# A change to a kernel

A Trainium2 kernel in Tile for eight cores. Each change is traced through the code before it is run; then its result is given, and at the end why.

## The inputs

From the reference program:

~~~python
kernel_name = 'mk_prb_d1_jaxref_r8_91c94c'
~~~

The reference program's inputs, by name, type and shape, before any split over the cores:

~~~text
L0_attn_x: bfloat16 [8, 512, 128]
L0_attn_Wq: bfloat16 [128, 512]
L0_attn_Wk: bfloat16 [128, 512]
L0_attn_Wv: bfloat16 [128, 512]
L0_attn_Wa: bfloat16 [128, 512]
L0_attn_ba: bfloat16 [512]
L0_attn_Wo: bfloat16 [512, 128]
L0_attn_gamma: bfloat16 [128]
L0_attn_beta: bfloat16 [128]
L0_ffn_Wqkv: bfloat16 [6, 128, 3072]
L0_ffn_q_scale: bfloat16 [6, 64]
L0_ffn_k_scale: bfloat16 [6, 64]
L0_ffn_Wo: bfloat16 [6, 1024, 128]
L0_ffn_ln_g: bfloat16 [6, 128]
L0_ffn_ln_b: bfloat16 [6, 128]
L0_ffn_W1: bfloat16 [6, 128, 682]
L0_ffn_b1: bfloat16 [6, 682]
L0_ffn_W2: bfloat16 [6, 341, 128]
L0_ffn_b2: bfloat16 [6, 128]
~~~

## The kernel

This version passes the check below. Lines that stand in the diff are not repeated here, as marked.

~~~python
import numpy as np
import ml_dtypes
from concourse import mybir
import concourse.bass as bass
F32 = mybir.dt.float32
BF = mybir.dt.bfloat16
ALU = mybir.AluOpType
ACT = mybir.ActivationFunctionType
# ... lines 9 to 15 stand in the diff
    return {"L0_attn_x": (("core_a", "core_b", "hbm"), None, None)}
def _consts():
    P = np.arange(128)
    cols = {}
    parts = []
    n = 0
    def put(name, arr):
        nonlocal n
        a = np.zeros((128, arr.shape[1]), np.float32)
        a[: arr.shape[0]] = arr
        cols[name] = (n, arr.shape[1])
        parts.append(a)
        n += arr.shape[1]
# ... lines 29 to 44 stand in the diff
    i4[32, :32] = 1
    put("i4", i4)
    i = np.arange(32)[:, None]
    j = np.arange(64)[None, :]
    band = np.where((i <= j) & (j <= i + 32), 0.0, NEG)
    m1 = np.zeros((33, 2, 64))
    m1[:32, 0] = band
    m1[:32, 1] = band
    m1[32, 0, :32] = NEG
    put("m1", m1.reshape(33, 128))
    put("m1z", m1[:32].reshape(32, 128))
    half = np.arange(0, 64, 2).astype(np.float64)
    inv = 1.0 / 10000.0 ** (half / 64)
    t = np.arange(512)
    ang = t[None, :] * inv[:, None]
    sc = ((half + 25.6) / 89.6)[:, None] ** ((t - 256) / 16.0)[None, :]
    cs, sn = np.cos(ang), np.sin(ang)
    base = np.stack([cs * sc, sn * sc, cs / sc, sn / sc], 1)
    put("base", np.tile(base, (4, 1, 1)).reshape(128, 2048))
    tt = np.arange(128)
    M = np.zeros((128, 9, 128))
    T0, T1 = tt[:, None], tt[None, :]
    for li, h in enumerate([1, 2, 4, 8, 16, 32, 64]):
        same = (T0 // h) == (T1 // h)
        odd = ((T1 // h) % 2) == 1
        M[:, li] = same & np.where(odd, T0 <= T1, T0 > T1)
    M[:, 7] = T0 <= T1
    M[:, 8] = T0 > T1
    put("M", M.reshape(128, 1152))
    mk = np.zeros((128, 6, 32))
    s = np.arange(32)[:, None]
    u = np.arange(32)[None, :]
    for li, h in enumerate([0, 1, 2, 4, 8, 16]):
        m = (s == u) if h == 0 else (((s // h) % 2 == 0) & (u // h == s // h + 1))
        mk[:, li] = np.tile(m, (4, 1))
    put("mk", mk.reshape(128, 192))
    nk = np.zeros((128, 128))
    nk[:64, :64] = 1
    nk[64:, 64:] = 1
    put("nk", nk)
    o1 = np.zeros((128, 256))
    o1[0] = 1
    put("ones", o1)
    return np.concatenate(parts, 1).astype(bf), cols
def kernel(tc, ins, outs):
    nc = tc.nc
    V, S, G, T = nc.vector, nc.scalar, nc.gpsimd, nc.tensor
    out = outs[0]
    carr, cc = _consts()
    cdram = nc.inline_tensor(carr, name="kconsts")
    idf = nc.inline_tensor(np.eye(128, dtype=np.float32), name="kident")
    x_in = ins["L0_attn_x"]
    pools = [
        tc.sbuf_pool(name="cst", bufs=1),
        tc.sbuf_pool(name="wt", bufs=1),
        tc.sbuf_pool(name="wk", bufs=2),
        tc.sbuf_pool(name="gl", bufs=1),
        tc.psum_pool(name="ps", bufs=1),
    ]
    cst, wt, wk, gl, pp = [p.__enter__() for p in pools]
    def sm(name, dt=F32):
        return pp.tile([128, 512 if dt == F32 else 1024], dt, name=name, tag="p", bufs=8)
    mm = T.matmul
    xtok = cst.tile([128, 4, 128], BF, name="xtok")
    nc.sync.dma_start(out=xtok[:], in_=x_in[0].rearrange("(a p) c -> p a c", p=128))
    ncol = carr.shape[1]
    call = cst.tile([128, ncol], BF, name="call")
    c1 = cc["base"][0]
    c2 = cc["M"][0]
    nc.sync.dma_start(out=call[:, 0:c1], in_=cdram[:, 0:c1])
    wqkv, wqk, wo, w1, w2 = [], [], [], [], []
    Wq, Wo_, W1_, W2_, B1_ = (ins["L0_ffn_" + k] for k in ("Wqkv", "Wo", "W1", "W2", "b1"))
    vecs = cst.tile([56, 128], BF, name="vecs")
    G.memset(vecs[:], 0.0)
    qks = cst.tile([12, 64], BF, name="qks")
    gvec = cst.tile([2, 128], BF, name="gvec")
    def load_layer(l):
        a = wt.tile([128, 2048], BF, name="wst", tag="wst", bufs=1)
        nc.sync.dma_start(out=a[:], in_=Wq[l][:, 0:2048])
        av = wt.tile([128, 1024], BF, name="wvv", tag="wvv", bufs=2)
        nc.sync.dma_start(out=av[:], in_=Wq[l][:, 2048:3072])
        o = wt.tile([128, 8, 128], BF, name="wo", tag="wo", bufs=2)
        nc.sync.dma_start(out=o[:], in_=Wo_[l].rearrange("(k p) c -> p k c", p=128))
        u = wt.tile([128, 2, 384], BF, name="w1", tag="w1", bufs=2)
        G.memset(u[:, :, 341:384], 0.0)
        nc.sync.dma_start(out=u[:, :, 0:341], in_=W1_[l].rearrange("c (x n) -> c x n", x=2))
        d = wt.tile([128, 3, 128], BF, name="w2", tag="w2", bufs=2)
        G.memset(d[64:128, 2, :], 0.0)
        nc.sync.dma_start(out=d[:, 0:2, :], in_=W2_[l][0:256].rearrange("(k p) c -> p k c", p=128))
        nc.sync.dma_start(out=d[0:85, 2, :], in_=W2_[l][256:341])
        qk = wt.tile([128, 8, 2, 4, 32], BF, name="wqk", tag="wqk", bufs=2)
        for s_ in range(2):
            for x in range(2):
                G.tensor_copy(qk[:, 4 * s_ : 4 * s_ + 4, x], a[:, 1024 * s_ : 1024 * s_ + 1024].rearrange("c (g a x d) -> c x g a d", g=4, a=4, x=2)[:, x])
        wqk.append(qk)
        wqkv.append(av)
        wo.append(o)
        w1.append(u)
        w2.append(d)
    load_layer(0)
    nc.sync.dma_start(out=call[:, c1:c2], in_=cdram[:, c1:c2])
    nc.sync.dma_start(out=qks[0:6, :], in_=ins["L0_ffn_q_scale"][:, :])
    nc.sync.dma_start(out=qks[6:12, :], in_=ins["L0_ffn_k_scale"][:, :])
    nc.sync.dma_start(out=vecs[0:6, :], in_=ins["L0_ffn_ln_g"][:, :])
    nc.sync.dma_start(out=vecs[6:12, :], in_=ins["L0_ffn_ln_b"][:, :])
    nc.sync.dma_start(out=vecs[12:18, :], in_=ins["L0_ffn_b2"][:, :])
    nc.sync.dma_start(out=vecs[18:19, :], in_=ins["L0_attn_gamma"][:].unsqueeze(0))
    nc.sync.dma_start(out=vecs[19:20, :], in_=ins["L0_attn_beta"][:].unsqueeze(0))
    for x in range(2):
        r0 = 20 + 18 * x
        nc.sync.dma_start(out=vecs[r0 : r0 + 12, :], in_=B1_[:, 341 * x : 341 * x + 256].rearrange("l (m p) -> l m p", p=128))
        nc.sync.dma_start(out=vecs[r0 + 12 : r0 + 18, 0:85], in_=B1_[:, 341 * x + 256 : 341 * x + 341])
    gW = {}
    for k in ("Wq", "Wk", "Wv", "Wa"):
        gW[k] = wt.tile([128, 512], BF, name="g" + k)
        nc.sync.dma_start(out=gW[k][:], in_=ins["L0_attn_" + k][:, :])
    gWo = wt.tile([128, 4, 128], BF, name="gWo")
    nc.sync.dma_start(out=gWo[:], in_=ins["L0_attn_Wo"][:].rearrange("(k p) c -> p k c", p=128))
    ba = cst.tile([128, 512], BF, name="ba")
    G.memset(ba[:], 0.0)
    nc.sync.dma_start(out=ba[0:1, :], in_=ins["L0_attn_ba"][:].unsqueeze(0))
    nc.sync.dma_start(out=call[:, c2:ncol], in_=cdram[:, c2:ncol])
    identf = cst.tile([128, 128], F32, name="identf")
    nc.sync.dma_start(out=identf[:], in_=idf[:, :])
    load_layer(1)
    def K(name, rows=128):
# ... lines 171 to 178 stand in the diff
    base = K("base").rearrange("p (s t) -> p s t", s=4)
    Mx = K("M").rearrange("p (l t) -> p l t", l=9)
    mk = K("mk").rearrange("p (l t) -> p l t", l=6)
    nk = K("nk")
    ones = K("ones")
    eps = cst.tile([128, 1], F32, name="eps")
# ... lines 185 to 197 stand in the diff
    V.tensor_copy(colv[:], pv[:, 0:56])
    pq = sm("pq")
    qkr = cst.tile([12, 2, 4, 32], BF, name="qkr")
    V.tensor_copy(qkr[:], qks[:].rearrange("l (x d) -> l x d", x=2).unsqueeze(2).to_broadcast([12, 2, 4, 32]))
    for x in range(2):
        mm(pq[:, 12 * x : 12 * x + 12], qkr[:, x].rearrange("l a d -> l (a d)"), ident[0:12, 0:12], start=True, stop=True)
    qkv_s = cst.tile([128, 2, 12], F32, name="qkv_s")
    V.tensor_copy(qkv_s[:], pq[:, 0:24].rearrange("p (x l) -> p x l", x=2))
    nqs = cst.tile([128, 2, 12], F32, name="nqs")
    V.tensor_scalar(nqs[:], qkv_s[:], -1.0, None, op0=ALU.mult)
    S.preload_act_table_set("natural_log_exp_and_others")
    last = [None]
    nosync = mybir.DependencyInfo(mybir.DependencyClass.NoSync, mybir.DependencyReason.DATA)
    def act(*a, **k):
        ins_ = S.activation(*a, **k)
        if last[0] is not None:
            tc.add_manual_dep(ins_.ins, last[0].ins.name, nosync, reason="act set")
        since.append(ins_)
        return ins_
    since = []
    def act_gelu(parts):
        before = list(since)
        gs = [act(o, i_, ACT.Gelu, bias=b_) for o, i_, b_ in parts]
        for g_ in gs:
            for e_ in before:
                tc.add_manual_dep(g_.ins, e_.ins.name, nosync, reason="act set")
        p_ = S.preload_act_table_set("natural_log_exp_and_others")
        for g_ in gs:
            tc.add_manual_dep(p_.ins, g_.ins.name, nosync, reason="act set")
        last[0] = p_
        since.clear()
    def ln_core(src, n, o32, nm):
        cen = sm("cen_" + nm)
        mm(cen[:, 0:n], cenM, src, start=True, stop=True)
        sq = wk.tile([128, n], BF, name="lnsq", tag=f"lnsq{n}", bufs=(1 if n > 256 else 2))
        S.activation(sq[:], cen[:, 0:n], ACT.Square)
        va = cen[:, 256 : 256 + n]
        mm(va, meanM, sq[:], start=True, stop=True)
        lv = wk.tile([128, n], F32, name="lnlv", tag=f"lnlv{n}", bufs=(1 if n > 256 else 2))
        act(lv[:], va, ACT.Ln, bias=eps[:])
        rs = wk.tile([128, n], F32, name="lnrs", tag=f"lnrs{n}", bufs=(1 if n > 256 else 2))
        act(rs[:], lv[:], ACT.Exp, scale=-0.5)
        V.tensor_mul(o32, cen[:, 0:n], rs[:])
    xp = sm("xp", BF)
    for a in range(4):
        T.transpose(xp[:, 128 * a : 128 * a + 128], xtok[:, a, :], ident)
    xT = cst.tile([128, 512], BF, name="xT")
    S.activation(xT[:], xp[:, 0:512], ACT.Copy)
    xn = cst.tile([128, 512], F32, name="xn")
    for c in range(2):
        ln_core(xT[:, C * c : C * c + C], C, xn[:, C * c : C * c + C], "x0")
    def tables(l):
        tabs = []
        for s in range(2):
            tb = wk.tile([128, 2, 2, 512], BF, name=f"tab{s}", tag=f"tab{s}", bufs=1)
            ci = 6 * s + l
            for x in range(2):
                V.tensor_scalar(tb[:, 0, x, :], base[:, 2 * s, :], qkv_s[:, x, ci : ci + 1], None, op0=ALU.mult)
                src = (qkv_s if x == 0 else nqs)[:, x, ci : ci + 1]
                V.tensor_scalar(tb[:, 1, x, :], base[:, 2 * s + 1, :], src, None, op0=ALU.mult)
            tabs.append(tb)
        return tabs
    def first_xs(c):
        xs = wk.tile([128, 290], BF, name="xs", tag=f"xs{c}")
        src = xn[:, C * c : C * c + C]
# ... lines 263 to 268 stand in the diff
            G.memset(xs[:, 0:32], 0.0)
            G.memset(xs[64:128, 32:33], 0.0)
# ... lines 271 to 436 stand in the diff
        else:
            G.tensor_copy(x2[64:128, 0:1], x2prev[64:128, C : C + 1])
        xh = wk.tile([128, C], BF, name="xh", tag=f"xh{c}", bufs=1)
        ln_core(x2[:, 0:C], C, xh[:], "f")
        yield 2.0
        xf = wk.tile([128, C], BF, name="xf", tag=f"xf{c}", bufs=1)
        V.tensor_scalar(xf[:], xh[:], colv[:, l : l + 1], colv[:, 6 + l : 7 + l], op0=ALU.mult, op1=ALU.add)
        hb = [sm("hp") for _ in range(3)]
        slot = {(1, 0): (0, 0), (1, 1): (0, C), (1, 2): (1, 0), (0, 0): (1, C), (0, 1): (2, 0), (0, 2): (2, C)}
        hp = {}
        for y in (1, 0):
            for m in range(3):
                i_, o = slot[y, m]
                hp[y, m] = hb[i_][:, o : o + C]
                mm(hp[y, m], w1[l][:, y, 128 * m : 128 * m + 128], xf[:], start=True, stop=True)
        def b1c(y, m):
            i_ = 20 + 18 * y + (2 * l + m if m < 2 else 12 + l)
            return colv[:, i_ : i_ + 1]
        yield 3.0
        ge = wk.tile([128, 3, C], BF, name="ge", tag=f"ge{c}", bufs=1)
        act_gelu([(ge[:, m], hp[1, m], b1c(1, m)) for m in range(3)])
        ac = wk.tile([128, 3, C], BF, name="ac", tag=f"ac{c}", bufs=1)
        for m in range(3):
            V.scalar_tensor_tensor(ac[:, m], hp[0, m], b1c(0, m), ge[:, m], op0=ALU.add, op1=ALU.mult)
        yp = sm("y2p")
        for m in range(3):
            mm(yp[:, 0:C], w2[l][:, m, :], ac[:, m, :], start=(m == 0), stop=(m == 2))
        b2 = colv[:, 12 + l : 13 + l]
        xs = None
        if l < NL - 1:
            xs = wk.tile([128, 290], BF, name="xs", tag=f"xs{c}")
            V.scalar_tensor_tensor(xs[0:64, 32 : 32 + C], yp[0:64, 0:C], b2[0:64], x1[0:64], op0=ALU.add, op1=ALU.add)
            V.scalar_tensor_tensor(xs[64:128, 33 : 33 + C], yp[64:128, 0:C], b2[64:128], x1[64:128], op0=ALU.add, op1=ALU.add)
        xo = wk.tile([128, C], F32, name="xo", tag=f"xo{c}", bufs=2)
        V.scalar_tensor_tensor(xo[:], yp[:, 0:C], b2, x1[:], op0=ALU.add, op1=ALU.add)
        res["xs", c], res["xo", c] = xs, xo
        yield 2.0
    basef = cst.tile([128, 512], F32, name="basef")
    def gla():
        xg1 = gl.tile([128, 512], BF, name="xg1")
        V.tensor_copy(xg1[:], xn[:])
        xg2 = gl.tile([128, 512], BF, name="xg2")
        for c in range(2):
            ln_core(xg1[:, C * c : C * c + C], C, xg2[:, C * c : C * c + C], "g")
        xg = gl.tile([128, 512], BF, name="xg")
        V.tensor_scalar(xg[:], xg2[:], colv[:, 18:19], colv[:, 19:20], op0=ALU.mult, op1=ALU.add)
        G.tensor_add(basef[:], xn[:], xT[:])
        for P in range(4):
            yield from gla_pair(P, xg)
    def flat(t_):
        return t_.rearrange("p a t -> p (a t)")
    def gla_pair(P, xg):
        ps = slice(128 * P, 128 * P + 128)
        qT = gl.tile([128, 512], BF, name="qT")
        kr = gl.tile([128, 512], BF, name="kr")
        for nm, dst in (("Wq", qT), ("Wk", kr)):
            b = sm("gqk")
            mm(b[:], gW[nm][:, ps], xg[:], start=True, stop=True)
            S.activation(dst[:], b[:], ACT.Copy)
        yield 1
        ksq = gl.tile([128, 512], BF, name="ksq")
        G.tensor_mul(ksq[:], kr[:], kr[:])
        n2 = sm("gn2")
        mm(n2[:], nk[:], ksq[:], start=True, stop=True)
        n3 = gl.tile([128, 512], F32, name="n3")
        V.tensor_scalar(n3[:], n2[:], 1e-24, None, op0=ALU.max)
        act(n3[:], n3[:], ACT.Ln)
        act(n3[:], n3[:], ACT.Exp, scale=-0.5)
        kT = gl.tile([128, 512], BF, name="kT")
        G.tensor_mul(kT[:], n3[:], kr[:])
        yield 1
        vt = gl.tile([128, 4, 128], BF, name="vt")
        la = gl.tile([128, 512], F32, name="la")
        b = sm("gv")
        for c in range(4):
            mm(b[:, 128 * c : 128 * c + 128], xg[:, 128 * c : 128 * c + 128], gW["Wv"][:, ps], start=True, stop=True)
        S.activation(vt[:].rearrange("p c t -> p (c t)"), b[:], ACT.Copy)
        z = sm("gz")
        for c in range(4):
            mm(z[:, 128 * c : 128 * c + 128], xg[:, 128 * c : 128 * c + 128], gW["Wa"][:, ps], start=True, stop=False)
            mm(z[:, 128 * c : 128 * c + 128], ones[:, 0:128], ba[:, ps], start=False, stop=True)
        az = gl.tile([128, 512], F32, name="az")
        act(az[:], z[:], ACT.Abs)
        act(az[:], az[:], ACT.Exp, scale=-1.0)
        act(az[:], az[:], ACT.Ln, bias=one1[:])
        V.scalar_tensor_tensor(la[:], z[:], 0.0, az[:], op0=ALU.min, op1=ALU.subtract)
        yield 1
        lhi = gl.tile([128, 512], BF, name="lhi")
        G.tensor_copy(lhi[:], la[:])
        llo = gl.tile([128, 512], BF, name="llo")
        G.tensor_sub(llo[:], la[:], lhi[:])
        af = gl.tile([128, 4, 2, 128], BF, name="af")
        G.memset(af[:].rearrange("p c r t -> p (c r t)"), 0.0)
        def expo(li, dst):
            b = sm("gG")
            for c in range(4):
                cs = slice(128 * c, 128 * c + 128)
                mm(b[:, cs], lhi[:, cs], Mx[:, li, :], start=True, stop=False)
                mm(b[:, cs], llo[:, cs], Mx[:, li, :], start=False, stop=True)
            act(dst[:], b[:], ACT.Exp)
            return b
        acc = gl.tile([128, 2, 4, 32], BF, name="acc")
        def gram(a_, b_, off, sz, step):
            gg_ = [sm("gram"), sm("gram")]
            for c in range(4):
                for b in range(128 // step):
                    for par in range(2):
                        rs_ = slice(64 * par, 64 * par + 64)
                        t0 = 128 * c + step * b
                        pb = step * b if step < 128 else 0
                        mm(gg_[par][pb : pb + sz, sz * c : sz * c + sz], a_[rs_, t0 : t0 + sz], b_[rs_, t0 + off : t0 + off + sz], start=True, stop=True, tile_position=(64 * par, pb))
            return gg_
        def maskmul(dst, gg_, mi):
            for par in range(2):
                V.tensor_mul(dst[:, par], gg_[par][:, 0:128].rearrange("p (n t) -> p n t", t=32), mk[:, mi, :].unsqueeze(1).to_broadcast([128, 4, 32]))
        maskmul(acc[:], gram(kT, qT, 0, 32, 32), 0)
        for li, h in enumerate([1, 2, 4, 8, 16, 32, 64]):
            E_ = gl.tile([128, 512], BF, name="E_", bufs=2)
            expo(li, E_)
            QK = gl.tile([128, 512], BF, name="QK", bufs=2)
            for half_, src in ((0, kT), (1, qT)):
                vsl = lambda t_: t_[:].rearrange("p (n r h) -> p n r h", r=2, h=h)[:, :, half_, :]
                V.tensor_mul(vsl(QK), vsl(E_), vsl(src))
            yield 1
            if h <= 16:
                tmp = gl.tile([128, 2, 4, 32], BF, name="gtmp", bufs=2)
                maskmul(tmp[:], gram(QK, QK, 0, 32, 32), li + 1)
                G.tensor_add(acc[:], acc[:], tmp[:])
            else:
                gg_ = gram(QK, QK, h, h, 2 * h)
                for u in range(64 // h):
                    r0 = 2 * h * u
                    for par in range(2):
                        S.activation(af[r0 : r0 + h, :, par, r0 + h : r0 + 2 * h], gg_[par][r0 : r0 + h, 0 : 4 * h].rearrange("p (n t) -> p n t", t=h), ACT.Copy)
        yield 1
        for b in range(4):
            rs_ = slice(32 * b, 32 * b + 32)
            G.tensor_copy(af[rs_, :, :, 32 * b : 32 * b + 32].rearrange("p c r t -> p r c t"), acc[rs_])
        at = gl.tile([128, 4], F32, name="at")
        E2 = gl.tile([128, 512], BF, name="E_", bufs=2)
        b = expo(7, E2)
        act(at[:], b[:].rearrange("p (c t) -> p c t", c=4)[:, :, 127], ACT.Exp)
        Qp = gl.tile([128, 512], BF, name="Qp", tag="ksq")
        V.tensor_mul(Qp[:], qT[:], E2[:])
        E3 = gl.tile([128, 512], BF, name="E_", bufs=2)
        expo(8, E3)
        Ks = gl.tile([128, 512], BF, name="Ks", tag="kr")
        V.tensor_mul(Ks[:], kT[:], E3[:])
        yield 1
        kst = gl.tile([128, 3, 128], BF, name="kst")
        kb = sm("kstp", BF)
        for c in range(3):
            T.transpose(kb[:, 128 * c : 128 * c + 128], Ks[:, 128 * c : 128 * c + 128], ident)
        S.activation(kst[:].rearrange("p c t -> p (c t)"), kb[:, 0:384], ACT.Copy)
        Sp = None
        Sb = [None]
        kv = sm("kv")
        for c in range(3):
            for par in range(2):
                mm(kv[64 * par : 64 * par + 64, 64 * c : 64 * c + 64], kst[:, c, 64 * par : 64 * par + 64], vt[:, c, 64 * par : 64 * par + 64], start=True, stop=True)
        for c in range(3):
            kvv = kv[:, 64 * c : 64 * c + 64]
            Sn = gl.tile([128, 64], F32, name="Sn", bufs=2)
            if c == 0:
                V.tensor_copy(Sn[:], kvv)
            else:
                V.scalar_tensor_tensor(Sn[:], Sp[:], at[:, c : c + 1], kvv, op0=ALU.mult, op1=ALU.add)
            sb_ = gl.tile([128, 64], BF, name=f"Sb{c}")
            G.tensor_copy(sb_[:], Sn[:])
            Sb.append(sb_)
            Sp = Sn
        yield 1
        oT = gl.tile([128, 512], BF, name="oT")
        o_ = sm("go")
        for c in range(4):
            for par in range(2):
                rs_ = slice(64 * par, 64 * par + 64)
                mm(o_[rs_, 128 * c : 128 * c + 128], vt[:, c, 64 * par : 64 * par + 64], af[:, c, par, :], start=True, stop=(c == 0))
                if c:
                    mm(o_[rs_, 128 * c : 128 * c + 128], Sb[c][rs_, :], Qp[rs_, 128 * c : 128 * c + 128], start=False, stop=True)
        S.activation(oT[:], o_[:], ACT.Copy)
        y = sm("gy")
        mm(y[:], gWo[:, P, :], oT[:], start=True, stop=True)
        V.tensor_add(basef[:], basef[:], y[:])
    xss = [first_xs(0), first_xs(1)]
    tabd = {}
    def stream(c):
        xs, xr = xss[c], xn[:, C * c : C * c + C]
        for l in range(NL):
            if c == 0:
                tabd[l] = tables(l)
                if 0 < l < NL - 1:
                    load_layer(l + 1)
# ... lines 630 to 636 stand in the diff
            xs, xr = res["xs", c], res["xo", c][:]
    res, hist = {}, {}
    streams = [[0.0, 0, stream(0), 1.0], [24.0, 1, stream(1), 1.0], [30.0, 2, gla(), 4.5]]
    while streams:
        cur = min(streams)
        try:
            cur[0] += next(cur[2]) * cur[3]
        except StopIteration:
            streams.remove(cur)
    xres = [res["xo", 0][:], res["xo", 1][:]]
    mine = cst.tile([128, 4, 128], BF, name="mine")
    fo = sm("fo")
    fs = basef
    for c in range(2):
        V.tensor_add(fs[:, C * c : C * c + C], basef[:, C * c : C * c + C], xres[c])
# ... lines 652 to 662 stand in the diff
        p.__exit__(None, None, None)
~~~

## The check

Each version is built for the chip and then run in the instruction-level simulator with its race detector on. The run must end, and the outputs must be finite and agree with the reference within bounds. A version can fail by a data race, a semaphore race, a deadlock, NaN or inf, wrong values, a read of memory that it has not written, or a refusal by the build. The simulator fills memory that was never written with NaN and refuses most reads of bytes that still belong to an earlier tile. Tile gives a tile its slot at its first write; tiles of one tag take their slots in the order in which the code first writes them, while other ready work may be reordered; a deadlock over slots is found when the kernel is built. The race detector takes semaphore waits and drains, with what follows from them, as order. Queue order serves between TensorE's matmuls and transposes, except in the row-tile case below; on another engine it does not order a compute instruction's write after an earlier compute instruction's read, whatever the distance. It also counts as data races, when nothing orders them, two engines on one PSUM bank and 32-partition quadrant, reads included; two matmuls from different row tiles of one tiling mode into one bank and quadrant; and two Pool instructions in which different Q7 cores both read or both write the same 16 partitions, the cores being counted from each operand's start partition. A wait on an engine's compute instruction covers its earlier compute instructions. Most reads of SBUF or PSUM bytes last written under another tensor's name are refused, padding included.

## Change 1, to the kernel above

~~~diff
--- before.py
+++ after.py
@@ -9,7 +9,8 @@
 AX = mybir.AxisListType
 NEG = -1e30
 NL = 6
-ACTB = 2
+ACTB = 1
+SUBLAG = 5.0
 C = 256
 bf = ml_dtypes.bfloat16
 def input_shard_spec():
@@ -29,16 +30,15 @@
     put("ident", np.eye(128))
     put("cen", np.eye(128) - 1.0 / 128)
     put("mean", np.full((128, 128), 1.0 / 128))
-    nq = np.zeros((128, 4, 128))
-    for p in P:
+    nq = np.zeros((128, 8, 128))
+    sel = np.zeros((64, 8, 128))
+    for s in range(2):
         for g in range(4):
-            nq[p, g, 4 * g + p // 32] = 1
-    put("nq", nq.reshape(128, 512))
-    sel = np.zeros((16, 4, 128))
-    for g in range(4):
-        for a in range(4):
-            sel[4 * g + a, g, 32 * a : 32 * a + 32] = 1
-    put("sel", sel.reshape(16, 512))
+            for p in P:
+                nq[p, 4 * s + g, 32 * s + 4 * g + p // 32] = 1
+                sel[32 * s + 4 * g + p // 32, 4 * s + g, p] = 1
+    put("nq", nq.reshape(128, 1024))
+    put("sel", sel.reshape(64, 1024))
     i4 = np.zeros((33, 128))
     for w in range(4):
         i4[:32, 32 * w : 32 * w + 32] = np.eye(32)
@@ -171,8 +171,8 @@
         o, w = cc[name]
         return call[0:rows, o : o + w]
     ident, cenM, meanM = K("ident"), K("cen"), K("mean")
-    nq = K("nq").rearrange("p (g m) -> p g m", g=4)
-    sel = K("sel").rearrange("p (g m) -> p g m", g=4)
+    nq = K("nq").rearrange("p (g m) -> p g m", g=8)
+    sel = K("sel").rearrange("p (g m) -> p g m", g=8)
     i4 = K("i4")
     m1 = K("m1").rearrange("p (t j) -> p t j", t=2)
     m1z = K("m1z").rearrange("p (t j) -> p t j", t=2)
@@ -185,13 +185,10 @@
     G.memset(eps[:], 1e-5)
     one1 = cst.tile([128, 1], F32, name="one1")
     G.memset(one1[:], 1.0)
-    vws = []
-    for c in range(2):
-        vw = cst.tile([128, 8, 512], BF, name=f"vw{c}")
-        if c == 0:
-            G.memset(vw[0:32, 0, :], 0.0)
-            G.memset(vw[64:96, 0, :], 0.0)
-        vws.append(vw)
+    vwt = cst.tile([128, 16, 512], BF, name="vwt")
+    G.memset(vwt[0:32, 0, :], 0.0)
+    G.memset(vwt[64:96, 0, :], 0.0)
+    vws = [vwt[:, 4 * i : 4 * i + 4, :] for i in range(4)]
     pv = sm("pv")
     mm(pv[:, 0:56], vecs[:], ident[0:56, 0:56], start=True, stop=True)
     colv = cst.tile([128, 56], F32, name="colv")
@@ -263,6 +260,7 @@
         V.tensor_copy(xs[0:64, 32 : 32 + C], src[0:64])
         V.tensor_copy(xs[64:128, 33 : 33 + C], src[64:128])
         return xs
+    QU = G
     def halo_xs(c, xs, prev):
         if c == 0:
             G.memset(xs[:, 0:33], 0.0) if False else None
@@ -271,166 +269,156 @@
         else:
             G.tensor_copy(xs[:, 0:32], prev[:, 256:288])
             G.tensor_copy(xs[64:128, 32:33], prev[64:128, 288:289])
-    def attn(l, c, xs, xres, tabs, res):
-        cur = xs[:, 32 : 32 + C]
-        tsl = slice(C * c, C * c + C)
-        Rq = wk.tile([128, 4, 2, C], BF, name="Rq", tag=f"Rq{c}", bufs=1)
-        Rk = wk.tile([128, 4, 2, 32 + C], BF, name="Rk", tag=f"Rk{c}", bufs=1)
-        hist["Rk", l, c] = Rk
-        if c == 0:
-            G.memset(Rk[:, :, :, 0:32], 0.0)
-        else:
-            G.tensor_copy(Rk[:, :, :, 0:32], hist["Rk", l, 0][:, :, :, C : C + 32])
-        def proj(s, gg, raw):
-            for g2 in range(2):
-                g = 2 * gg + g2
+    H = 128
+    def attn(l, i, xs, tabs, yp):
+        c, hf = i // 2, i % 2
+        cur = xs[:, 32 + H * hf : 32 + H * hf + H]
+        tsl = slice(H * i, H * i + H)
+        Rq = wk.tile([128, 4, 2, H], BF, name="Rq", tag=f"Rq{i}", bufs=1)
+        Rk = wk.tile([128, 4, 2, 32 + H], BF, name="Rk", tag=f"Rk{i}", bufs=1)
+        Kd = Rk[:, :, :, 32:]
+        def proj(s_, raw):
+            for gg in range(2):
                 pb = sm("qkp")
-                wv = wqk[l][:, 4 * s + g].rearrange("c x a d -> c x (a d)")
+                for g2 in range(2):
+                    wv = wqk[l][:, 4 * s_ + 2 * gg + g2].rearrange("c x a d -> c x (a d)")
+                    for x in range(2):
+                        o = (2 * g2 + x) * H
+                        mm(pb[:, o : o + H], wv[:, x], cur, start=True, stop=True)
+                S.activation(raw[:, 2 * gg : 2 * gg + 2].rearrange("p g x t -> p (g x t)"), pb[:], ACT.Copy)
+        def squares(s_, raw, np_, eng):
+            sq = wk.tile([128, 4, 2, H], BF, name=f"sq{s_}", tag=f"sq{s_}", bufs=2)
+            eng.tensor_mul(sq[:], raw[:], raw[:])
+            return sq
+        def sqmm(s_, sq, np_, first, last_):
+            for g in range(4):
                 for x in range(2):
-                    mm(pb[:, C * x : C * x + C], wv[:, x], cur, start=True, stop=True)
-                S.activation(raw[:, g].rearrange("p x t -> p (x t)"), pb[:], ACT.Copy)
-        def rot(s, gg, raw, dst, eng):
-            gsl = slice(2 * gg, 2 * gg + 2)
-            tb = tabs[s]
-            t1 = wk.tile([128, 2, 2, C], BF, name="t1", tag="t1", bufs=3)
-            V.tensor_mul(t1[:], raw[:, gsl], tb[:, 0, :, tsl].unsqueeze(1).to_broadcast([128, 2, 2, C]))
-            uu = wk.tile([128, 2, 2, C], BF, name="uu", tag="uu", bufs=3)
-            eng.tensor_mul(uu[:], raw[:, gsl], tb[:, 1, :, tsl].unsqueeze(1).to_broadcast([128, 2, 2, C]))
-            V.tensor_add(dst[:, gsl, 0], t1[:, :, 0], uu[:, :, 1])
-            V.tensor_add(dst[:, gsl, 1], t1[:, :, 1], uu[:, :, 0])
-        def norm(s, np_):
-            nn = wk.tile([128, C], F32, name="nn", tag=f"nn{c}", bufs=1)
-            V.tensor_scalar(nn[:], np_[:, 0:C], 1e-24, None, op0=ALU.max)
-            act(nn[:], nn[:], ACT.Ln)
-            rr = wk.tile([128, C], BF, name="rr", tag=f"rr{s}{c}", bufs=1)
-            act(rr[:], nn[:], ACT.Exp, scale=-0.5)
-            return rr
-        def bcmul(rr, gg, dst):
-            gsl = slice(2 * gg, 2 * gg + 2)
-            bc = wk.tile([128, 2, C], BF, name="bc", tag="bc", bufs=2)
-            bp = sm("bcp")
-            for g2 in range(2):
-                mm(bp[:, C * g2 : C * g2 + C], sel[:, 2 * gg + g2, :], rr[:], start=True, stop=True)
-            S.activation(bc[:].rearrange("p g t -> p (g t)"), bp[:], ACT.Copy)
-            V.tensor_mul(dst[:, gsl], dst[:, gsl], bc[:].unsqueeze(2).to_broadcast([128, 2, 2, C]))
-        def squares(s, gg, raw, np_, eng):
-            sq = wk.tile([128, 2, 2, C], BF, name=f"sq{s}", tag=f"sq{s}", bufs=2)
-            eng.tensor_mul(sq[:], raw[:, 2 * gg : 2 * gg + 2], raw[:, 2 * gg : 2 * gg + 2])
-            for g2 in range(2):
-                g = 2 * gg + g2
-                for x in range(2):
-                    mm(np_[:, 0:C], nq[:, g, :], sq[:, g2, x, :], start=(g == 0 and x == 0), stop=(g == 3 and x == 1))
-        Kd = Rk[:, :, :, 32:]
-        rq = wk.tile([128, 4, 2, C], BF, name="raw0", tag=f"raw0{c}", bufs=1)
-        rk = wk.tile([128, 4, 2, C], BF, name="raw1", tag=f"raw1{c}", bufs=1)
-        for gg in range(2):
-            proj(0, gg, rq)
-        npq = sm("npq")
-        yield 1.6
-        for gg in range(2):
-            proj(1, gg, rk)
-            squares(0, gg, rq, npq, G)
-        yield 2.0
-        npk = sm("npk")
-        for gg in range(2):
-            squares(1, gg, rk, npk, V)
-            rot(0, gg, rq, Rq[:], V)
-            yield 2.0
-        rrk = norm(1, npk)
-        for gg in range(2):
-            rot(1, gg, rk, Kd, V)
-            yield 2.0
-        rrq = norm(0, npq)
-        vt_ = wk.tile([128, 2, 1024], BF, name="vtok", tag=f"vtok{c}", bufs=1)
-        hist["vt", l, c] = vt_
+                    mm(np_[:, 0:H], nq[:, 4 * s_ + g, :], sq[:, g, x, :], start=(first and g == 0 and x == 0), stop=(last_ and g == 3 and x == 1))
+        def rot(s_, raw, dst, eng):
+            tb = tabs[s_]
+            t1 = wk.tile([128, 4, 2, H], BF, name="t1", tag="t1", bufs=3)
+            uu = wk.tile([128, 4, 2, H], BF, name="uu", tag="uu", bufs=3)
+            eng.tensor_mul(uu[:], raw[:], tb[:, 1, :, tsl].unsqueeze(1).to_broadcast([128, 4, 2, H]))
+            V.tensor_mul(t1[:], raw[:], tb[:, 0, :, tsl].unsqueeze(1).to_broadcast([128, 4, 2, H]))
+            V.tensor_add(dst[:, :, 0], t1[:, :, 0], uu[:, :, 1])
+            V.tensor_add(dst[:, :, 1], t1[:, :, 1], uu[:, :, 0])
+        rq = wk.tile([128, 4, 2, H], BF, name="raw0", tag=f"raw0{i}", bufs=1)
+        rk = wk.tile([128, 4, 2, H], BF, name="raw1", tag=f"raw1{i}", bufs=1)
+        np_ = sm("np")
+        proj(0, rq)
+        sq0 = squares(0, rq, np_, G)
+        yield 1.2
+        proj(1, rk)
+        sq1 = squares(1, rk, np_, V)
+        sqmm(1, sq1, np_, True, False)
+        yield 1.2
+        rot(1, rk, Kd, V)
+        sqmm(0, sq0, np_, False, True)
+        yield 1.5
+        nn = wk.tile([128, H], F32, name="nn", tag=f"nn{i}", bufs=1)
+        V.tensor_scalar(nn[:], np_[:, 0:H], 1e-24, None, op0=ALU.max)
+        act(nn[:], nn[:], ACT.Ln)
+        rr = wk.tile([128, H], BF, name="rr", tag=f"rr{i}", bufs=1)
+        act(rr[:], nn[:], ACT.Exp, scale=-0.5)
+        rot(0, rq, Rq, QU)
+        vt_ = wk.tile([128, 1024], BF, name="vtok", tag=f"vtok{i}", bufs=1)
         Wv = wqkv[l].rearrange("c (k par d) -> c par k d", par=2, d=64)
-        for tt in range(2):
-            for par in range(2):
-                vp = sm("vp")
-                mm(vp[:], xs[:, 32 + 128 * tt : 160 + 128 * tt], Wv[:, par], start=True, stop=True)
-                S.activation(vt_[:, tt, 512 * par : 512 * par + 512], vp[:], ACT.Copy)
-        vw = vws[c]
+        for par in range(2):
+            vp = sm("vp")
+            mm(vp[:], cur, Wv[:, par], start=True, stop=True)
+            S.activation(vt_[:, 512 * par : 512 * par + 512], vp[:], ACT.Copy)
+        vw = vws[i]
         for par in range(2):
             ds_ = slice(512 * par, 512 * par + 512)
             for wm in range(4):
-                src = vt_[32 * wm : 32 * wm + 32, :, ds_]
-                p0 = 64 * par + 32
-                nc.sync.dma_start(out=vw[p0 : p0 + 32, wm : wm + 5 : 4, :], in_=src)
+                src = vt_[32 * wm : 32 * wm + 32, ds_]
                 p0 = 64 * par
+                nc.sync.dma_start(out=vw[p0 + 32 : p0 + 64, wm, :], in_=src)
                 if wm < 3:
-                    nc.sync.dma_start(out=vw[p0 : p0 + 32, wm + 1 : wm + 6 : 4, :], in_=src)
-                else:
-                    nc.sync.dma_start(out=vw[p0 : p0 + 32, 4, :], in_=src[:, 0])
-                    if c == 1:
-                        nc.sync.dma_start(out=vw[p0 : p0 + 32, 0, :], in_=hist["vt", l, 0][96:128, 1, ds_])
-        for gg in range(2):
-            bcmul(rrk, gg, Kd)
-            bcmul(rrq, gg, Rq[:])
-            yield 2.5
-        ngm = wk.tile([128, 4, 2, 4], F32, name="ngm", tag=f"ngm{c}", bufs=1)
-        Pn = wk.tile([128, 2, 2, 64, 8], BF, name="Pn", tag=f"raw1{c}", bufs=1)
-        m1c = (m1 if c == 0 else m1z)
+                    nc.sync.dma_start(out=vw[p0 : p0 + 32, wm + 1, :], in_=src)
+            if i:
+                nc.sync.dma_start(out=vw[p0 : p0 + 32, 0, :], in_=hist["vt", l, i - 1][96:128, ds_])
+        hist["vt", l, i] = vt_
+        yield 1.5
+        for s_, dst in ((1, Kd), (0, Rq)):
+            bc = wk.tile([128, 4, H], BF, name="bc", tag="bc", bufs=2)
+            bp = sm("bcp")
+            for g in range(4):
+                mm(bp[:, H * g : H * g + H], sel[:, 4 * s_ + g, :], rr[:], start=True, stop=True)
+            S.activation(bc[:].rearrange("p g t -> p (g t)"), bp[:], ACT.Copy)
+            V.tensor_mul(dst[:, :, :, 0:H], dst[:, :, :, 0:H], bc[:].unsqueeze(2).to_broadcast([128, 4, 2, H]))
+        if i == 0:
+            G.memset(Rk[:, :, :, 0:32], 0.0)
+        else:
+            G.tensor_copy(Rk[:, :, :, 0:32], hist["Rk", l, i - 1][:, :, :, H : H + 32])
+        hist["Rk", l, i] = Rk
+        yield 2.0
+        ngm = wk.tile([128, 2, 2, 4], F32, name="ngm", tag=f"ngm{i}", bufs=1)
+        Pn = wk.tile([128, 2, 64, 8], BF, name="Pn", tag=f"raw1{i}", bufs=1)
+        m1c = (m1 if i == 0 else m1z)[:, 0]
+        sps = [sm("s1"), sm("s1")]
+        for par in range(2):
+            mm(sps[par][:].rearrange("p (h j) -> p h j", j=64), i4, m1c.unsqueeze(1).to_broadcast([128, 8, 64]), start=True, stop=False)
         for a in range(4):
-            sp = sm("s1")
-            spv = sp[:].rearrange("p (t g j) -> p t g j", t=2, g=4)
-            mm(spv, i4, m1c.unsqueeze(2).to_broadcast([128, 2, 4, 64]), start=True, stop=False)
+            ap, par = a // 2, a % 2
             rs_ = slice(32 * a, 32 * a + 32)
-            for tt in range(2):
-                for g in range(4):
-                    for x in range(2):
-                        for w in range(4):
-                            q0 = 128 * tt + 32 * w
-                            o = 256 * tt + 64 * g
-                            mm(sp[32 * w : 32 * w + 32, o : o + 64], Rq[rs_, g, x, q0 : q0 + 32], Rk[rs_, g, x, q0 : q0 + 64], start=False, stop=(x == 1 and tt == 1 and g == 3),
-                               tile_position=(32 * a, 32 * w))
-            V.tensor_reduce(ngm[:, a], spv, axis=AX.X, op=ALU.max, negate=(a < ACTB))
-            if a < ACTB:
-                V.tensor_scalar(ngm[:, a], ngm[:, a], 8.0, None, op0=ALU.mult)
-                for tt in range(2):
+            for g in range(4):
+                o = 256 * ap + 64 * g
+                for x in range(2):
+                    for w in range(4):
+                        q0 = 32 * w
+                        mm(sps[par][32 * w : 32 * w + 32, o : o + 64], Rq[rs_, g, x, q0 : q0 + 32], Rk[rs_, g, x, q0 : q0 + 64], start=False, stop=(x == 1 and ap == 1 and g == 3),
+                           tile_position=(32 * a, 32 * w))
+        yield 2.0
+        for par in range(2):
+            spv = sps[par][:].rearrange("p (t g j) -> p t g j", t=2, g=4)
+            V.tensor_reduce(ngm[:, par], spv, axis=AX.X, op=ALU.max, negate=(par < ACTB))
+            if par < ACTB:
+                V.tensor_scalar(ngm[:, par], ngm[:, par], 8.0, None, op0=ALU.mult)
+                for ap in range(2):
                     for g in range(4):
-                        act(Pn[:, tt, a % 2, :, a // 2 + 2 * g], spv[:, tt, g], ACT.Exp, scale=8.0, bias=ngm[:, a, tt, g : g + 1])
+                        act(Pn[:, par, :, ap + 2 * g], spv[:, ap, g], ACT.Exp, scale=8.0, bias=ngm[:, par, ap, g : g + 1])
             else:
-                td = wk.tile([128, 2, 4, 64], F32, name="td", tag="td", bufs=2)
-                V.tensor_tensor(td[:], spv, ngm[:, a].unsqueeze(3).to_broadcast([128, 2, 4, 64]), op=ALU.subtract)
-                act(Pn[:, :, a % 2, :, a // 2 : 8 : 2].rearrange("p t j g -> p t g j"), td[:], ACT.Exp, scale=8.0)
-            yield 2.0
-        pt = wk.tile([128, 8, C], BF, name="pt", tag=f"pt{c}", bufs=1)
-        for tt in range(2):
-            hs = wk.tile([128, 2, 32, 8], BF, name="hs", tag=f"hs{c}", bufs=1)
-            V.tensor_add(hs[:], Pn[:, tt, :, 0:32], Pn[:, tt, :, 32:64])
-            den = wk.tile([128, 16], F32, name="den", tag=f"den{c}", bufs=2)
-            V.tensor_reduce(den[:].rearrange("p (r k) -> p r k", r=2), hs[:].rearrange("p r j k -> p r k j"), axis=AX.X, op=ALU.add)
-            V.reciprocal(den[:], den[:])
-            rd = wk.tile([128, 16], BF, name="rd", tag=f"rd{c}", bufs=2)
-            V.tensor_copy(rd[:], den[:])
-            V.tensor_mul(Pn[:, tt], Pn[:, tt], rd[:].rearrange("p (r k) -> p r k", r=2).unsqueeze(2).to_broadcast([128, 2, 64, 8]))
-            tp = sm("tp", BF)
-            for k in range(8):
-                T.transpose(tp[:, 128 * k : 128 * k + 128], Pn[:, tt, :, :, k].rearrange("p r j -> p (r j)"), ident)
-            S.activation(pt[:, :, 128 * tt : 128 * tt + 128], tp[:].rearrange("p (k q) -> p k q", k=8), ACT.Copy)
-            yield 2.0
-        ot = wk.tile([128, 8, C], BF, name="ot", tag=f"raw0{c}", bufs=1)
-        for kk in range(4):
+                td = wk.tile([128, 2, 4, 64], F32, name="td", tag="td", bufs=1)
+                V.tensor_tensor(td[:], spv, ngm[:, par].unsqueeze(3).to_broadcast([128, 2, 4, 64]), op=ALU.subtract)
+                act(Pn[:, par].rearrange("p j (g t) -> p t g j", t=2), td[:], ACT.Exp, scale=8.0)
+        yield 2.5
+        pt = wk.tile([128, 8, H], BF, name="pt", tag=f"pt{i}", bufs=1)
+        hs = wk.tile([128, 2, 32, 8], BF, name="hs", tag="hs", bufs=2)
+        V.tensor_add(hs[:], Pn[:, :, 0:32], Pn[:, :, 32:64])
+        den = wk.tile([128, 16], F32, name="den", tag=f"den{i}", bufs=1)
+        V.tensor_reduce(den[:].rearrange("p (r k) -> p r k", r=2), hs[:].rearrange("p r j k -> p r k j"), axis=AX.X, op=ALU.add)
+        V.reciprocal(den[:], den[:])
+        rd = wk.tile([128, 16], BF, name="rd", tag=f"rd{i}", bufs=1)
+        V.tensor_copy(rd[:], den[:])
+        V.tensor_mul(Pn[:], Pn[:], rd[:].rearrange("p (r k) -> p r k", r=2).unsqueeze(2).to_broadcast([128, 2, 64, 8]))
+        tp = sm("tp", BF)
+        for k in range(8):
+            T.transpose(tp[:, H * k : H * k + H], Pn[:, :, :, k].rearrange("p r j -> p (r j)"), ident)
+        S.activation(pt[:].rearrange("p k q -> p (k q)"), tp[:], ACT.Copy)
+        yield 2.5
+        ot = wk.tile([128, 8, H], BF, name="ot", tag=f"raw0{i}", bufs=1)
+        for kk in range(2):
             op = sm("op")
-            for k2 in range(2):
-                k = 2 * kk + k2
-                for w in range(8):
+            for k4 in range(4):
+                k = 4 * kk + k4
+                for w in range(4):
                     for par in range(2):
                         rs_ = slice(64 * par, 64 * par + 64)
-                        o = C * k2 + 32 * w
+                        o = H * k4 + 32 * w
                         mm(op[rs_, o : o + 32], vw[rs_, w, 64 * k : 64 * k + 64], pt[rs_, k, 32 * w : 32 * w + 32], start=True, stop=True, tile_position=(64 * par, 64 * par))
-            S.activation(ot[:, 2 * kk : 2 * kk + 2].rearrange("p k t -> p (k t)"), op[:], ACT.Copy)
-            yield 0.7
-        yp = sm("yp")
+            S.activation(ot[:, 4 * kk : 4 * kk + 4].rearrange("p k t -> p (k t)"), op[:], ACT.Copy)
+            yield 0.8
         for b in range(8):
-            mm(yp[:, 0:C], wo[l][:, b, :], ot[:, b, :], start=(b == 0), stop=(b == 7))
+            mm(yp[:, H * hf : H * hf + H], wo[l][:, b, :], ot[:, b, :], start=(b == 0), stop=(b == 7))
+        yield 0.5
+    def attn_out(l, c, yp, xres, res):
         x2 = wk.tile([128, 258], BF, name="x2s", tag=f"x2s{c}")
         V.tensor_add(x2[0:64, 0:C], yp[0:64, 0:C], xres[0:64])
         V.tensor_add(x2[64:128, 1 : C + 1], yp[64:128, 0:C], xres[64:128])
         x1 = wk.tile([128, C], F32, name="x1", tag=f"x1{c}")
         V.tensor_add(x1[:], yp[:, 0:C], xres)
         res["x2", c], res["x1", c] = x2, x1
-        yield 2.5
     def ffn(l, c, x2, x2prev, x1, res):
         if c == 0:
             G.memset(x2[64:128, 0:1], 0.0)
@@ -630,7 +618,18 @@
             halo_xs(c, xs, hist["xs", l] if c else None)
             hist["xs", l] = xs if c == 0 else hist["xs", l]
             yield 0.5
-            yield from attn(l, c, xs, xr, tabd[l], res)
+            yp = sm("yp")
+            subs = [[0.0, 0, attn(l, 2 * c, xs, tabd[l], yp)], [SUBLAG, 1, attn(l, 2 * c + 1, xs, tabd[l], yp)]]
+            while subs:
+                u = min(subs)
+                try:
+                    d_ = next(u[2])
+                    u[0] += 2 * d_
+                    yield d_
+                except StopIteration:
+                    subs.remove(u)
+            attn_out(l, c, yp, xr, res)
+            yield 2.0
             if c == 0:
                 hist["x2", l] = res["x2", 0]
             yield from ffn(l, c, res["x2", c], hist["x2", l], res["x1", c], res)
@@ -652,11 +651,11 @@
     for a in range(4):
         T.transpose(fo[:, 128 * a : 128 * a + 128], fs[:, 128 * a : 128 * a + 128], identf[:])
     S.activation(mine[:].rearrange("p a c -> p (a c)"), fo[:], ACT.Copy)
-    every = vws[0]
-    with tc.collective(replica_groups=[list(range(8))], shared_outs=[every[:]], sems=1) as cl:
+    every = vwt[:, 0:8, :]
+    with tc.collective(replica_groups=[list(range(8))], shared_outs=[every], sems=1) as cl:
         (recv,) = cl.sems
-        cl.remote_dma_broadcast_einops(every[:], mine[:].rearrange("p a c -> p (a c)"), remote_sem=recv, repeat="R p f -> S p R f")
-        cl.wait_inc(recv, 16, acquire=[every[:]])
+        cl.remote_dma_broadcast_einops(every, mine[:].rearrange("p a c -> p (a c)"), remote_sem=recv, repeat="R p f -> S p R f")
+        cl.wait_inc(recv, 16, acquire=[every])
     for r in range(8):
         nc.sync.dma_start(out=out[r].rearrange("(a p) c -> p a c", p=128), in_=every[:, r, :].rearrange("p (a c) -> p a c", a=4))
     for p in reversed(pools):
~~~

### Trace

1. The hunks in order.
 - Constants: `ACTB` 2→1, new `SUBLAG = 5.0`. `nq` becomes (128, 8, 128) and `sel` (64, 8, 128), so `call` gains 1024 bf16 columns.
 - `K("nq")` and `K("sel")` are viewed with g=8.
 - The two `vw{c}` tiles [128, 8, 512] become one `vwt` [128, 16, 512] and four slices `vws[i]`.
 - `QU = G` is added.
 - `attn` handles 128 tokens (`H`) with index i = 2c+hf. Tags become `Rq{i}`, `Rk{i}`, `raw0{i}`, `vtok{i}` and so on. PSUM tiles now include `np`, two `s1`, one `tp`, two `op`, and a passed-in `yp`.
 - `attn_out` takes over the tail of the old `attn`.
 - `stream` interleaves two `attn` generators per chunk.
 - The collective uses `vwt[:, 0:8, :]`.

2. Constants. `nq[p, 4s+g, 32s+4g+p//32] = 1` sends the squares of side s, group g, head a to row 32s+4g+a. `sel` reads the same row back to 32 partitions. `put` pads to 128 rows with zeros. In `np_`, the rows not selected are 0, clamped to 1e-24 and turned into about 1e12; their `sel` rows are zero, so they add a finite zero. `c1` and `c2` follow the dictionary, so the constant DMAs still cover `nq` and `sel` before `base`. Closed.

3. Space, as changes in bytes per partition. `call` +2048. `Rk`: 2×4608 to 4×2560, +1024. `rr`: 4×512 to 4×256, −1024. `td`: one 2048-byte buffer fewer, −2048. `Rq`, `raw0`, `raw1`, `vtok`, `pt`, `sq`, `t1`, `uu`, `bc`, `nn`, `hs` and `vwt` keep their totals. The net is about zero, so space does not refuse the build.

4. `vwt`. Window wm of tile i gets its own 32 tokens at p0+32..p0+63, and hands them to slot wm+1 at p0..p0+31 for wm<3. Slot 0 comes from `hist["vt", l, i - 1][96:128, ds_]` when i>0. For i=0, slot 0 is the memset of `vwt[0:32, 0, :]` and `vwt[64:96, 0, :]`, which nothing overwrites before the collective. All 64 keys of every window have a writer.

5. Sub-stream order. Do the history reads come after their writers? Segment starts of sub 0 in u: 0, 2.4, 4.8, 7.8, 10.8, 14.8, 18.8, 23.8, 28.8, 30.4, 32.0. Sub 1 is the same plus 5. V of tile 0 is stored in the segment at 7.8 and read by tile 1 at 12.8; `hist["Rk", l, 0]` is set at 10.8 and read at 15.8. Both exist in time.

6. Across the streams, with bufs=1 on `vtok1` and `Rk1`. One layer sums to 0.5 + 2·16.5 + 2.0 + 7.0 = 42.5 for either stream, so the lag stays 24. Tile 1 stores V at 11.8; tile 2 reads it at 24+6.8 = 30.8; the next layer's `vtok1` is written at 54.3. `Rk1` is finished at 15.3, read at 33.8, and its successor is first written at 50.8. The last reader precedes the next first write in every layer, which closes a slot cycle here.

7. PSUM slots, tag "p", eight. Can more than eight be open in code order? Sub 0 holds `sps` from 14.8 to 18.8, sub 1 from 19.8 to 23.8, so these two pairs do not overlap. `np` overlaps itself briefly (7.4 to 7.8). `yp` is first written at 32.0, after both pairs are drained. A stream holds at most two across a yield in attention, or three `hp` in `ffn`. Three plus three plus the two `gram` tiles of `gla` is eight at most. Slots do not block.

8. Accumulation groups. `sqmm(1, ..., True, False)` starts `np_` and `sqmm(0, ..., False, True)` continues over the same columns, so they stay in order. In `yp`, half 0 is issued whole before half 1's `start=True`; clearing bits leaves half 0's finished data in place, as the Trainium skill's PSUM page states for `first_mm`. In `s1`, the mask matmul starts the whole bank and all others have `start=False`; values accumulate as meant, if the writes land.

9. Row tiles in `s1`. The old code made one `sp` per head index a, so only one row group wrote each score bank. The new code makes `sps = [sm("s1"), sm("s1")]` and picks `par = a % 2`, `ap = a // 2`. Trips:
 - a=0: `sps[0]`, columns 0..255, `tile_position=(0, 32 * w)`.
 - a=1: `sps[1]`, columns 0..255, row tile 32.
 - a=2: `sps[0]`, columns 256..511, `tile_position=(64, 32 * w)`.
 - a=3: `sps[1]`, columns 256..511, row tile 96.
 For w=0, a=0 and a=2 both write partitions 0..31 of one bank, from row tiles 0 and 64 of the same 32×32 mode. The same holds for w=1..3, and for a=1 against a=3 in the other bank.

10. Does anything order a=0 against a=2? Their columns are disjoint, both are on TensorE, and no other engine touches `sps[0]` between them: the first reader is `V.tensor_reduce(ngm[:, par], spv, ...)` after the `yield 2.0`. Between them stand only the 32 matmuls of a=1, on the same queue. The Trainium skill's PSUM page says that different row tiles cannot access one bank at the same time, that software must synchronise them, and that two such writes into one bank and quadrant raise the collision error. Queue order is not counted across these row tiles, and Tile gives these two TensorE instructions nothing more. Disjoint columns do not help, since the unit is bank × quadrant. The suspicion stands.

11. Do the other matmuls stay clear? `gram` keeps `gg_[par]` separate per row tile of 64. `op` uses `tile_position=(64 * par, 64 * par)`, so row tile 0 writes partitions 0..63 and row tile 64 writes 64..127, different quadrants. `qkp`, `vp`, `bcp` and `yp` use all 128 rows. Only `s1` breaks the rule.

12. Remaining operands. `Pn[:, par].rearrange("p j (g t) -> p t g j", t=2)` matches k = ap+2g of the other branch. `uu` on Pool reads and writes SBUF only and starts at partition 0. `tp` holds 8·128 = 1024 bf16 columns, one bank. Mask `m1[:, 0]` carries the first-window row for i=0 only. The collective on a slice of `vwt` is a shape [128, 8, 512] as before; the Trainium skill does not say whether a slice is taken there, and this remains a small doubt about the build.

13. Weighing. Space, slots, history reads and constants close. The `s1` sharing occurs in every tile of every layer, on every schedule, beginning with tile 0 of layer 0. The forecast is a data race in PSUM: matmuls of row tiles 0 and 64 (and 32 and 96) into one bank and quadrant, ordered by the queue alone. A build refusal over the collective's slice is a distant second.

Verdict before the run: it fails with a data race (chance of passing: 6 in 100).

### Result

The version failed with a data race.

~~~text
concourse.bass_interp.WorkerRaceCondition: Worker process crashed during simulation: 1 (exit code 1), 2 (exit code 1), 3 (exit code 1), 4 (exit code 1), 5 (exit code 1), 6 (exit code 1), 7 (exit code 1), 8 (exit code 1)
Worker 1 raised bass_rust.PsumBankConflict: PSUM bank conflict (core 0): PE WRITE(s1_445) and the earlier PE WRITE(s1_445) both use PSUM bank 4, partitions 0-31, and nothing orders them: the earlier instruction is PE instruction #256 and engine PE is only synchronized with PE instructions through #170. PSUM collision: two Tensor Engine matmuls from different row tiles (stationary operands at SBUF partitions 0 and 64, tiling mode 32x32) write the same PSUM bank quadrant (partitions 0-31 and 0-31) without ordering. The PE array runs different row tiles of one tiling mode concurrently; on trn2 th [cut]
Prior Instruction I-477 :  PE Matmult out=[dt.float32@s1_445_set+192:[[512, 32], [1, 64]]] in=[dt.bfloat16@Rk_251_set+1120:[[1280, 32], [1, 64]], dt.bfloat16@Rq_250_set+896:[[1024, 32], [1, 32]]] start_tensor_calc=False stop_tensor_calc=False tile_size=(32, 32) tile_position=(0, 0) ldweights=False  layer=timed_kernel
Current Instruction I-513 :  PE Matmult out=[dt.float32@s1_445_set+256:[[512, 32], [1, 64]]] in=[dt.bfloat16@Rk_251_set+81920:[[1280, 32], [1, 64]], dt.bfloat16@Rq_250_set+65536:[[1024, 32], [1, 32]]] start_tensor_calc=False stop_tensor_calc=False tile_size=(32, 32) tile_position=(64, 0) ldweights=False  layer=timed_kernel
Prior Instruction Traceback:
File "kernel.py", line 642, in kernel
cur[0] += next(cur[2]) * cur[3]
File "kernel.py", line 626, in stream
d_ = next(u[2])
File "kernel.py", line 370, in attn
mm(sps[par][32 * w : 32 * w + 32, o : o + 64], Rq[rs_, g, x, q0 : q0 + 32], Rk[rs_, g, x, q0 : q0 + 64], start=False, stop=(x == 1 and ap == 1 and 
~~~

## Trying a fix

Steps 9 and 10 found this fault. The message's s1_445, bank 4, partitions 0-31 is their w=0 pair: I-477 from row tile 0, I-513 from row tile 64. PE is synchronized only through #170, short of the earlier #256. Each `a` needs its own bank.

~~~diff
--- before.py
+++ after.py
@@ -357,30 +357,28 @@
         Pn = wk.tile([128, 2, 64, 8], BF, name="Pn", tag=f"raw1{i}", bufs=1)
         m1c = (m1 if i == 0 else m1z)[:, 0]
-        sps = [sm("s1"), sm("s1")]
-        for par in range(2):
-            mm(sps[par][:].rearrange("p (h j) -> p h j", j=64), i4, m1c.unsqueeze(1).to_broadcast([128, 8, 64]), start=True, stop=False)
         for a in range(4):
             ap, par = a // 2, a % 2
+            sp = sm("s1")
+            spv = sp[:, 0:256].rearrange("p (g j) -> p g j", g=4)
+            mm(spv, i4, m1c.unsqueeze(1).to_broadcast([128, 4, 64]), start=True, stop=False)
             rs_ = slice(32 * a, 32 * a + 32)
             for g in range(4):
-                o = 256 * ap + 64 * g
+                o = 64 * g
                 for x in range(2):
                     for w in range(4):
                         q0 = 32 * w
-                        mm(sps[par][32 * w : 32 * w + 32, o : o + 64], Rq[rs_, g, x, q0 : q0 + 32], Rk[rs_, g, x, q0 : q0 + 64], start=False, stop=(x == 1 and ap == 1 and g == 3),
+                        mm(sp[32 * w : 32 * w + 32, o : o + 64], Rq[rs_, g, x, q0 : q0 + 32], Rk[rs_, g, x, q0 : q0 + 64], start=False, stop=(x == 1 and g == 3),
                            tile_position=(32 * a, 32 * w))
-        yield 2.0
-        for par in range(2):
-            spv = sps[par][:].rearrange("p (t g j) -> p t g j", t=2, g=4)
-            V.tensor_reduce(ngm[:, par], spv, axis=AX.X, op=ALU.max, negate=(par < ACTB))
+            V.tensor_reduce(ngm[:, par, ap], spv, axis=AX.X, op=ALU.max, negate=(par < ACTB))
             if par < ACTB:
-                V.tensor_scalar(ngm[:, par], ngm[:, par], 8.0, None, op0=ALU.mult)
-                for ap in range(2):
-                    for g in range(4):
-                        act(Pn[:, par, :, ap + 2 * g], spv[:, ap, g], ACT.Exp, scale=8.0, bias=ngm[:, par, ap, g : g + 1])
+                V.tensor_scalar(ngm[:, par, ap], ngm[:, par, ap], 8.0, None, op0=ALU.mult)
+                for g in range(4):
+                    act(Pn[:, par, :, ap + 2 * g], spv[:, g], ACT.Exp, scale=8.0, bias=ngm[:, par, ap, g : g + 1])
             else:
-                td = wk.tile([128, 2, 4, 64], F32, name="td", tag="td", bufs=1)
-                V.tensor_tensor(td[:], spv, ngm[:, par].unsqueeze(3).to_broadcast([128, 2, 4, 64]), op=ALU.subtract)
-                act(Pn[:, par].rearrange("p j (g t) -> p t g j", t=2), td[:], ACT.Exp, scale=8.0)
+                td = wk.tile([128, 4, 64], F32, name="td", tag="td", bufs=2)
+                V.tensor_tensor(td[:], spv, ngm[:, par, ap].unsqueeze(2).to_broadcast([128, 4, 64]), op=ALU.subtract)
+                act(Pn[:, par, :, ap:8:2].rearrange("p j g -> p g j"), td[:], ACT.Exp, scale=8.0)
+            if a == 1:
+                yield 2.0
         yield 2.5
         pt = wk.tile([128, 8, H], BF, name="pt", tag=f"pt{i}", bufs=1)
~~~

Each score tile now has one row tile after its full-height mask matmul, and a reused slot waits for its readers. Each is read before the next is made, so no s1 tile stays open across a yield. Two `td` buffers of 1024 bytes replace one of 2048, and the yields still sum to 16.5. The index ap+2g is kept. The remaining risk is a later fault hidden so far, chiefly the collective on a slice of `vwt`. Chance of passing: 80 in 100.

The patched version passed the check.

The run confirms that one PSUM tile per head index clears the message, that slots suffice and that the build and simulator take the collective on the slice of `vwt`; the patched version was not run on a chip. The patch cures the fault. It gives up the two-head packing of each score bank and each paired reduce, subtract and `td` exponential, and `yield 2.0` no longer parts all score matmuls from their readers. No further place needs mending.

## Why change 1 failed

The deciding rule stands in the Trainium skill's PSUM page and in the message: different row tiles of one tiling mode may not write one bank and quadrant without ordering, disjoint columns included, and queue order does not serve. Before the change, `sp = sm("s1")` inside the loop over `a` protected these lines, since each head index filled a PSUM tile of its own.

The page reports error 1004 or wrong sums for real overlap. Whether this pair, with 35 instruction ids between (the last three matmuls of a=0 and the 32 of a=1), overlaps on a chip is unclear (not run).

The trace in hindsight. The forecast was right, and steps 9 and 10 decided it.

One phrase in step 9 is false: "only one row group wrote each score bank". In the old code `mm(spv, i4, ...)` also wrote it, with a 128-row operand; the true fact is that only one 32-row tile of the 32x32 mode wrote it.

The recounts of space (net zero), sub-stream times, 42.5 per layer and the head-to-column map hold. Step 12's doubt over the `vwt` slice is settled: the failing version was built with it, and the patched version passed with it. No second fault showed.

To carry over. When a change packs the outputs of several heads or groups into fewer PSUM tiles, list the row tile of every matmul per bank and 32-partition quadrant; two different row tiles of one mode there need separate banks or quadrants, or a wait or an explicit drain between them, even with disjoint columns.
